# A change to a kernel

A Trainium2 kernel in raw Bass. Each change is traced through the code before it is run; then its result is given, and at the end why.

## The inputs

From the reference program:

~~~python
kernel_name = 'mk_decoder_postln_d4_seqx_r4_c4b520'
~~~

The reference program's inputs, by name, type and shape:

~~~text
x: float32 [8, 256, 256]
ctx_1024: float32 [8, 77, 256]
L0_attn_qkv_w: float32 [256, 768]
L0_attn_qkv_b: float32 [768]
L0_attn_w1_write: float32 [256, 64]
L0_attn_w2_write: float32 [256, 64]
L0_attn_w1_read: float32 [256, 64]
L0_attn_w2_read: float32 [256, 64]
L0_attn_kv_geo_w: float32 [256, 512]
L0_attn_out_w: float32 [256, 256]
L0_attn_out_b: float32 [256]
L0_attn_kv_gate: float32 []
L0_attn_mem_scale: float32 [16]
L0_attn_decay_logits: float32 [16]
L0_xattn_ln1_w: float32 [256]
L0_xattn_ln1_b: float32 [256]
L0_xattn_ln2_w: float32 [256]
L0_xattn_ln2_b: float32 [256]
L0_xattn_Wq: float32 [256, 1024]
L0_xattn_Wkv: float32 [256, 2048]
L0_xattn_Wo: float32 [1024, 256]
L0_ffn_router_w: float32 [256, 8]
L0_ffn_w1: float32 [8, 256, 256]
L0_ffn_w2: float32 [8, 256, 256]
L0_ffn_shared_gate_up: float32 [256, 512]
L0_ffn_shared_down: float32 [256, 256]
L0_ffn_shared_gate_w: float32 [256, 1]
L1_attn_Wq: float32 [256, 256]
L1_attn_bq: float32 [256]
L1_attn_Wk: float32 [256, 256]
L1_attn_bk: float32 [256]
L1_attn_Wv: float32 [256, 256]
L1_attn_bv: float32 [256]
L1_xattn_ln1_g: float32 [256]
L1_xattn_ln1_b: float32 [256]
L1_xattn_ln2_g: float32 [256]
L1_xattn_ln2_b: float32 [256]
L1_xattn_Wq: float32 [256, 1024]
L1_xattn_Wkv: float32 [256, 2048]
L1_xattn_Wo: float32 [1024, 256]
L1_ffn_expert_sel: float32 [16, 256]
L1_ffn_keys: float32 [16, 256, 64]
L1_ffn_values: float32 [16, 64, 256]
L1_ffn_route_scale: float32 [1]
L2_attn_Wq_w: float32 [256, 256]
L2_attn_Wq_b: float32 [256]
L2_attn_Wk_w: float32 [256, 256]
L2_attn_Wk_b: float32 [256]
L2_attn_Wv_w: float32 [256, 256]
L2_attn_Wv_b: float32 [256]
L2_attn_Wo_w: float32 [256, 256]
L2_attn_Wo_b: float32 [256]
L2_xattn_Wq: float32 [256, 256]
L2_xattn_bq: float32 [256]
L2_xattn_Wk: float32 [256, 256]
L2_xattn_bk: float32 [256]
L2_xattn_Wv: float32 [256, 256]
L2_xattn_bv: float32 [256]
L2_xattn_Wp: float32 [256, 256]
L2_xattn_bp: float32 [256]
L2_ffn_rhs: float32 [256, 256]
L3_attn_W_in: float32 [1024, 256]
L3_attn_b_in: float32 [1024]
L3_attn_W_gate: float32 [512, 256]
L3_attn_b_gate: float32 [512]
L3_attn_W_out: float32 [256, 512]
L3_attn_b_out: float32 [256]
L3_attn_A_log: float32 [512, 16]
L3_attn_B_mat: float32 [512, 16]
L3_attn_C_mat: float32 [512, 16]
L3_attn_D_vec: float32 [512]
L3_xattn_Wq: float32 [256, 256]
L3_xattn_bq: float32 [256]
L3_xattn_Wk: float32 [256, 256]
L3_xattn_bk: float32 [256]
L3_xattn_Wv: float32 [256, 256]
L3_xattn_bv: float32 [256]
L3_xattn_Wo: float32 [256, 256]
L3_xattn_bo: float32 [256]
L3_ffn_gate_w: float32 [256, 8]
L3_ffn_w1: float32 [8, 256, 1024]
L3_ffn_w2: float32 [8, 1024, 256]
~~~

## The kernel

This version passes the check below. Parts that the changes do not touch are left out, as marked.

~~~python
from collections import namedtuple
from contextlib import ExitStack
import numpy as np
import concourse.bass as bass
from concourse import mybir
F32 = mybir.dt.float32
BF16 = mybir.dt.bfloat16
I32 = mybir.dt.int32
U32 = mybir.dt.uint32
ALU = mybir.AluOpType
ACT = mybir.ActivationFunctionType
AX = mybir.AxisListType
P = 128
B = 8
T = 256
# ... lines 16 to 19 left out
H = 16
# ... lines 21 to 23 left out
CTX = 77
EPS = 1e-5
MASKED = -1e30
BANK = 512
W_COLS = 9984
DH16 = D // H
HB = 64
# ... lines 31 to 47 left out
    at, out = 0, {}
# ... lines 49 to 52 left out
CONST = columns([("ident", 128), ("causal", 128), ("causal_t", 128), ("block", 128), ("tri", 128), ("ones", 128),
# ... lines 54 to 77 left out
def part(image, table, name, chunks=None):
    at, n = table[name]
    v = image[:, at:at + n]
    return v.rearrange("p (c n) -> p c n", c=chunks) if chunks else v
def tail_dve(nc, S, dve, meanwhile=None):
# ... lines 83 to 86 left out
        last = nc.vector.bn_aggr(S.mv[:, tt, :], S.bst[:, tt, :])
# ... lines 88 to 95 left out
        last = nc.vector.tensor_scalar(S.yn[:, tt, :], S.ysb[:, tt, :], S.mv[:, tt, 0:1], S.rstd[:, tt:tt + 1],
                                       ALU.subtract, ALU.mult)
# ... lines 98 to 119 left out
def tail_act(nc, S, act, slot, b):
# ... lines 121 to 123 left out
    nc.scalar.activation(S.x_t[:, :, bass.ds(b * T, T)],
                         S.O[:, slot, :].rearrange("p (c t) -> p c t", c=C), ACT.Copy).then_inc(S.o_free[slot], 1)
def pool_residual(nc, S, pool, b, bias=None):
# ... lines 127 to 135 left out
def dve_output(nc, S, dve, slot, meanwhile=None):
# ... lines 137 to 161 left out
def settle(engine, mark, total):
    engine.wait_ge(mark, total)
    engine.sem_inc(mark, -total)
def context_keys(nc, S, k, t):
    wk = part(S.arena[k % 2], PACK[k], "wk", C)
    for at, n in ((0, BANK), (BANK, B * CTX - BANK)):
# ... lines 168 to 171 left out
def cross16(nc, S, k, scale, first):
    W, TB, M = S.arena[k % 2], PACK[k], S.marks
    used = sum(n for _, n in TB.values())
    NK = B * CTX
    with ExitStack() as ctx:
        def sb(name, shape, dt=F32):
            return ctx.enter_context(nc.sbuf_tensor(f"{name}_{k}", shape, dt))
        v2 = W[:, used:used + B * H * 32].rearrange("p (b h m) -> p b h m", b=B, h=H)
        k_pad = W[:, used + B * H * 32:used + B * H * 32 + 4 * NK].rearrange("p (c n) -> p c n", c=4)
        prob_t = sb("prob_t", [P, C, 4, 2, T])
        k_nat = prob_t[:, 0, :, :, :].rearrange("p j s q -> p (j s q)")[:, 0:2 * NK].rearrange("p (t n) -> p t n", t=C)
# ... lines 183 to 185 left out
        rec = sb("rec", [P, C * T])
        attn_t = sb("attn_t", [P, 2, C, T])
        xres = sb("xres_own", [P, 2, TT, D])
        ysb = sb("ysb_own", [P, 2, TT, D])
# ... lines 190 to 198 stand in the diff
        @block.sync
        def _(sp):
# ... lines 201 to 217 left out
        def _(pe):
# ... lines 219 to 261 left out
            def scores_t(b, t):
# ... lines 263 to 270 left out
                for s in range(2):
                    for j in range(4):
                        last = nc.tensor.matmul(bank(j)[0:CTX, s * T:(s + 1) * T],
                                                k_pad[32 * j:32 * j + 17, 2 * t + s, b * CTX:(b + 1) * CTX],
                                                q_pad[32 * j:32 * j + 17, b % 3, 2 * t + s, :], start=True, stop=True)
                last.then_inc(M.st_full, 1)
            def product(b, t):
                pe.wait_ge(M.exp_done, 2 * b + t + 1)
                if t == 0:
# ... lines 280 to 294 stand in the diff
                pe.wait_ge(M.attn_ready, b + 1)
# ... lines 296 to 298 left out
                for tt in range(TT):
                    for t in range(C):
                        last = nc.tensor.matmul(y[:, tt * D:(tt + 1) * D], attn_t[:, b % 2, t, tt * P:(tt + 1) * P], wo[:, t, :],
# ... lines 302 to 358 left out
            settle(pe, M.neg_sb, B)
# ... lines 360 to 365 stand in the diff
        def _(act):
            bk_even, bk_odd = part(W, TB, "bk_even"), part(W, TB, "bk_odd")
            even, odd = part(S.const, CONST, "even"), part(S.const, CONST, "odd")
# ... lines 369 to 374 left out
            def exps(b, t):
                act.wait_ge(M.st_full, 2 * b + t + 1)
                nc.scalar.activation(prob_t[0:CTX, t, :, :, :].rearrange("p j s q -> p (j s q)"),
                                     S.R[0:CTX, :, :].rearrange("p a n -> p (a n)"), ACT.Exp).then_inc(M.exp_done, 1)
# ... lines 379 to 384 stand in the diff
                nc.scalar.activation(S.x_t[:, :, b * T:(b + 1) * T], y.rearrange("p (c t) -> p c t", c=C), ACT.Copy)\
                    .then_inc(M.xt_done, 1)
            act.wait_ge(S.weights_ready[k], 16)
            for t in range(C):
                act.wait_ge(M.k_full, t + 1)
                nc.scalar.activation(k_nat[:, t, :], S.R[:, t, 0:NK], ACT.Identity, bias=bk_odd[:, t:t + 1], scale=odd).then_inc(M.k_sb, 1)
            act.wait_ge(M.setup, 1)
            queries(0)
            for t in range(C):
# ... lines 394 to 399 stand in the diff
                    transposed(i - 4)
# ... lines 401 to 406 left out
            settle(act, M.setup, 1)
# ... lines 408 to 418 stand in the diff
                                        S.R[:].rearrange("p a (e n) -> p (a e) n", e=2)[:, :, 0:4 * CTX]
# ... lines 420 to 430 stand in the diff
                y = S_y if b < B - 1 else S_q
# ... lines 432 to 439 left out
            def normalised(b):
# ... lines 441 to 443 left out
                                                   rstd[:, b % 2, tt:tt + 1], ALU.subtract, ALU.mult)
# ... lines 445 to 455 stand in the diff
                    heads = S.O[0:CTX, pair % 2, :].rearrange("p (b g m) -> p b g m", b=2, m=32)[:, :, :, 16 * s:16 * s + 16]
                    bias = bv[0:CTX, :].rearrange("p (g m) -> p g m", m=32)[:, :, 16 * s:16 * s + 16]
                    for i in range(2):
                        last = nc.vector.tensor_tensor(v2[0:CTX, 2 * pair + i, s:H:2, 16 * s:16 * s + 16], heads[:, i, :, :], bias, ALU.add)
# ... lines 460 to 462 left out
            for i in range(B + 4):
# ... lines 464 to 477 left out
                if 0 <= i - 3 < B - 1:
# ... lines 479 to 485 stand in the diff
        @block.gpsimd
        def _(pool):
# ... lines 488 to 497 left out
            for b in range(B):
# ... lines 499 to 501 left out
                nc.gpsimd.tensor_tensor(rstd[:, b % 2, :], rstd[:, b % 2, :], part(S.const, CONST, "neg_half")[:, 0:TT], ALU.pow)\
# ... lines 503 to 506 left out
def causal16(nc, S, k, scale):
    W, TB, M = S.arena[k % 2], PACK[k], S.marks
    used = sum(n for _, n in TB.values())
    with ExitStack() as ctx:
        def sb(name, shape, dt=F32):
            return ctx.enter_context(nc.sbuf_tensor(f"{name}_{k}", shape, dt))
        q_pad = W[:, used:used + 3 * 4 * T].rearrange("p (b c n) -> p b c n", b=3, c=4)
        k_pad = W[:, used + 12 * T:used + 24 * T].rearrange("p (b c n) -> p b c n", b=3, c=4)
        prob_t = sb("prob_t", [P, 3, 4 * BANK])
        v2 = sb("v2", [P, 2, TT, H, 32])
# ... lines 517 to 519 left out
        rec = sb("rec", [P, C * T])
        attn_t = sb("attn_t", [P, 2, C, T])
# ... lines 522 to 526 left out
        ones2 = sb("ones2", [P, 2, 32])
        bq_s = sb("bq_s", [P, C])
        S_q, S_y, S_num, S_den = S.T[:, 0, :], S.T[:, 1, :], S.O[:, 0, :], S.O[:, 1, :]
        def bank(j):
            return S.R[:, j // 2, j % 2 * BANK:(j % 2 + 1) * BANK]
        def exps_of(kt, t, j, s):
            if kt == 0:
                return prob_t[:, t, j * BANK + s * T:j * BANK + (s + 1) * T]
            return prob_t[:, 2, j * BANK + (2 * t + s) * P:j * BANK + (2 * t + s + 1) * P]
# ... lines 536 to 558 left out
        def _(pe):
# ... lines 560 to 585 left out
            def scores(b, f):
# ... lines 587 to 604 left out
                for j in range(4):
                    last = nc.tensor.matmul(bank(j).rearrange("p (m n) -> p m n", m=m)[:, :, n - P:n], S.ident_b,
                                            causal.unsqueeze(1).to_broadcast([P, m, P]), start=False, stop=True,
                                            skip_group_check=True)
# ... lines 609 to 618 left out
            def scores_t(b, f):
# ... lines 620 to 625 left out
                kt = f // 2
                n = (TT - kt) * P
                for i, c in enumerate(range(4) if f == 2 else (2 * f, 2 * f + 1)):
                    for j in range(4):
                        nc.tensor.matmul(bank(j)[:, i * n:(i + 1) * n], k_pad[32 * j:32 * j + 17, b % 3, c, kt * P:(kt + 1) * P],
                                         q_pad[32 * j:32 * j + 17, b % 3, c, kt * P:T], start=(i == 0), stop=False,
                                         skip_group_check=True)
                m = BANK // n
                for j in range(4):
                    last = nc.tensor.matmul(bank(j).rearrange("p (m n) -> p m n", m=m)[:, :, 0:P], S.ident_b,
                                            causal_t.unsqueeze(1).to_broadcast([P, m, P]), start=False, stop=True,
                                            skip_group_check=True)
                last.then_inc(M.st_full, 1)
            def product(b, t, kt):
                if kt == 0:
                    pe.wait_ge(M.exp_done, 3 * b + t + 1)
                    if t == 0:
                        pe.wait_ge(M.v_sb, b + 1)
                        if b >= 1:
                            pe.wait_ge(M.attn_ready, b)
# ... lines 646 to 656 left out
                if kt == 1 and t == 1:
                    last.then_inc(M.pv_full, 1)
            def output(b):
                pe.wait_ge(M.attn_ready, b + 1)
# ... lines 661 to 751 left out
        def _(act):
            bk_even, bk_odd = part(W, TB, "bk_even"), part(W, TB, "bk_odd")
            even, odd = part(S.const, CONST, "even"), part(S.const, CONST, "odd")
# ... lines 755 to 770 left out
            def exps(b, f):
                act.wait_ge(M.st_full, 3 * b + f + 1)
                nc.scalar.activation(prob_t[:, f, :], S.R[:].rearrange("p a n -> p (a n)"), ACT.Exp).then_inc(M.exp_done, 1)
            def maxima(b):
                act.wait_ge(M.neg_full, b + 1)
                nc.scalar.activation(neg_t[:], S_y[0:H, 0:T], ACT.Copy).then_inc(M.neg_sb, 1)
# ... lines 777 to 807 left out
        def _(dve):
# ... lines 809 to 825 left out
            def quotient(b):
                dve.wait_ge(M.pv_full, b + 1)
                nc.vector.reciprocal(rec[:], S_den)
                dve.drain()
                nc.vector.tensor_tensor(attn_t[:, b % 2, :, :].rearrange("p c t -> p (c t)"), S_num, rec[:], ALU.mult)\
                    .then_inc(M.attn_ready, 1)
# ... lines 832 to 899 left out
def block16(nc, S, k, scale):
    W, TB, M = S.arena[k % 2], PACK[k], S.marks
    used = sum(n for _, n in TB.values())
    with ExitStack() as ctx:
        def sb(name, shape, dt=F32):
            return ctx.enter_context(nc.sbuf_tensor(f"{name}_{k}", shape, dt))
        q_pad = W[:, used:used + 3 * 4 * T].rearrange("p (b c n) -> p b c n", b=3, c=4)
        k_pad = W[:, used + 12 * T:used + 24 * T].rearrange("p (b c n) -> p b c n", b=3, c=4)
        prob_t = sb("prob_t", [P, 4, TT, 4, HB])
        v2 = sb("v2", [P, 3, TT, H, 32])
# ... lines 910 to 912 left out
        rec = sb("rec", [P, 2, T])
        attn_t = sb("attn_t", [P, 2, C, T])
        ones2 = sb("ones2", [P, 2, 32])
        bq_s = sb("bq_s", [P, C])
        S_q, S_y = S.T[:, 0, :], S.T[:, 1, :]
# ... lines 918 to 942 left out
        def _(pe):
# ... lines 944 to 1009 left out
            def product(b):
                pe.wait_ge(M.exp_done, b + 1)
                pe.wait_ge(M.v_sb, b + 1)
                if b >= 1:
                    pe.wait_ge(M.attn_ready, b)
                for t in range(C):
                    for qt in range(TT):
                        at = (t * TT + qt) * HB
                        for s in range(2):
                            for blk in range(2):
                                keys_of = slice(blk * HB, (blk + 1) * HB)
                                for j in range(4):
                                    nc.tensor.matmul(S.O[32 * j:32 * j + 32, blk, at:at + HB],
                                                     v2[keys_of, b % 3, qt, 8 * t + 2 * j + s, :],
                                                     prob_t[keys_of, j, qt, 2 * t + s, :], start=(s == 0), stop=(s == 1),
                                                     skip_group_check=True)
# ... lines 1026 to 1032 left out
                last.then_inc(M.pv_full, 1)
            def output(b):
                pe.wait_ge(M.attn_ready, b + 1)
# ... lines 1036 to 1098 left out
        def _(act):
            bk_even, bk_odd = part(W, TB, "bk_even"), part(W, TB, "bk_odd")
            even, odd = part(S.const, CONST, "even"), part(S.const, CONST, "odd")
# ... lines 1102 to 1121 left out
            def maxima(b):
                act.wait_ge(M.neg_full, b + 1)
                nc.scalar.activation(neg_t[:], S_y[0:H, 0:T], ACT.Copy).then_inc(M.neg_sb, 1)
# ... lines 1125 to 1149 left out
        def _(dve):
# ... lines 1151 to 1167 left out
            def quotient(b):
                dve.wait_ge(M.pv_full, b + 1)
# ... lines 1170 to 1175 left out
                last.then_inc(M.attn_ready, 1)
# ... lines 1177 to 1230 left out
def geometry16(nc, S, k, scale):
    W, TB, M = S.arena[k % 2], PACK[k], S.marks
# ... lines 1233 to 1237 left out
        at = [(i, name) for i in range(-AHEAD, B + 4) for name, of in jobs.items() if 0 <= i + of < B]
# ... lines 1239 to 1242 left out
    with ExitStack() as ctx:
        def sb(name, shape, dt=F32):
            return ctx.enter_context(nc.sbuf_tensor(f"{name}_{k}", shape, dt))
        v2 = W[:, used:used + 4 * TT * H * 32].rearrange("p (b t h m) -> p b t h m", b=4, t=TT, h=H)
# ... lines 1247 to 1264 left out
        prob_t = sb("prob_t", [P, 3, 4 * BANK])
# ... lines 1266 to 1271 left out
        rec = sb("rec", [P, C * T])
        attn_t = sb("attn_t", [P, 2, C, T])
        xres = sb("xres_own", [P, 2, TT, D])
        ysb = sb("ysb_own", [P, 2, TT, D])
# ... lines 1276 to 1284 stand in the diff
            if kt == 0:
                return prob_t[:, t, j * BANK + s * T:j * BANK + (s + 1) * T]
            return prob_t[:, 2, j * BANK + (2 * t + s) * P:j * BANK + (2 * t + s + 1) * P]
# ... lines 1288 to 1312 left out
        def _(pe):
# ... lines 1314 to 1402 left out
            def scores(b, f):
# ... lines 1404 to 1421 left out
                for j in range(4):
                    last = nc.tensor.matmul(bank(j).rearrange("p (m n) -> p m n", m=m)[:, :, n - P:n], S.ident_b,
                                            causal.unsqueeze(1).to_broadcast([P, m, P]), start=False, stop=True,
                                            skip_group_check=True)
# ... lines 1426 to 1432 left out
            def scores_t(b, f):
# ... lines 1434 to 1439 left out
                kt = f // 2
                n = (TT - kt) * P
                for i, c in enumerate(range(4) if f == 2 else (2 * f, 2 * f + 1)):
                    for j in range(4):
                        nc.tensor.matmul(bank(j)[:, i * n:(i + 1) * n], k_pad[32 * j:32 * j + 17, b % 3, c, kt * P:(kt + 1) * P],
                                         q_pad[32 * j:32 * j + 17, b % 3, c, kt * P:T], start=(i == 0), stop=False,
                                         skip_group_check=True)
                m = BANK // n
                for j in range(4):
                    last = nc.tensor.matmul(bank(j).rearrange("p (m n) -> p m n", m=m)[:, :, 0:P], S.ident_b,
                                            causal_t.unsqueeze(1).to_broadcast([P, m, P]), start=False, stop=True,
                                            skip_group_check=True)
                last.then_inc(M.st_full, 1)
            def product(b, t, kt):
                if kt == 0:
                    pe.wait_ge(M.exp_done, 3 * b + t + 1)
# ... lines 1456 to 1469 stand in the diff
                pe.wait_ge(M.attn_ready, b + 1)
                if b < B - 1:
# ... lines 1472 to 1475 left out
                for tt in range(TT):
                    for t in range(C):
                        last = nc.tensor.matmul(y[:, tt * D:(tt + 1) * D], attn_t[:, b % 2, t, tt * P:(tt + 1) * P], wo[:, t, :],
# ... lines 1479 to 1550 left out
            settle(pe, M.q_dma, 16 * B)
            settle(pe, M.max_done, 3 * B)
# ... lines 1553 to 1559 stand in the diff
            settle(pe, M.feat_ready, B)
            settle(pe, M.kg_ready, B)
        @block.scalar
        def _(act):
            even, odd = part(S.const, CONST, "even"), part(S.const, CONST, "odd")
# ... lines 1565 to 1571 left out
            def line_parts(i, w, tt):
                if (i, f"l{'wr'[w]}{tt}") in line_at:
                    line_full()
                    nc.scalar.activation(lines[:, tt, w, :], S_q[:, 0:384], ACT.Copy).then_inc(M.qb_done, 1)
            def geometric(i, tt):
                if tt == 0 and (i, "ng0") in mixed_at:
                    mixed_full()
                    nc.scalar.activation(geo[:, 0, :, :].rearrange("p a n -> p (a n)"), S_y, ACT.Copy).then_inc(M.yb_done, 1)
                if tt == 1 and (i, "ng1") in line_at:
                    line_full()
                    nc.scalar.activation(geo[:, 1, :, :].rearrange("p a n -> p (a n)"), S_q, ACT.Copy).then_inc(M.qb_done, 1)
# ... lines 1583 to 1586 left out
            def keys(i):
                if (i, "kt") in mixed_at:
# ... lines 1589 to 1592 left out
                    for t in range(C):
                        nc.scalar.activation(k_nat[:, t, :], S_y[:, t * T:(t + 1) * T], ACT.Identity, bias=even, scale=odd)
                    for t in range(C):
                        last = nc.scalar.activation(k_pad[:, b % 3, 2 * t, :], S_y[:, t * T:(t + 1) * T], ACT.Identity, bias=odd, scale=even)
# ... lines 1597 to 1606 left out
            def exps(b, f):
                act.wait_ge(M.st_full, 3 * b + f + 1)
                nc.scalar.activation(prob_t[:, f, :], S.R[:].rearrange("p a n -> p (a n)"), ACT.Exp).then_inc(M.exp_done, 1)
            def maxima(b):
# ... lines 1611 to 1622 stand in the diff
                nc.scalar.activation(S.x_t[:, :, b * T:(b + 1) * T], y.rearrange("p (c t) -> p c t", c=C), ACT.Copy)\
                    .then_inc(M.yb_done, 1)
# ... lines 1625 to 1627 left out
            act.wait_ge(M.setup, 1)
            for i in range(-AHEAD, B + 4):
# ... lines 1630 to 1637 stand in the diff
                    exps(i - 1, 0)
                line_parts(i, 0, 1)
# ... lines 1640 to 1649 left out
                geometric(i, 1)
            settle(act, M.setup, 1)
# ... lines 1652 to 1662 stand in the diff
                    dve.wait_ge(M.qd_full, from_line[0])
                    nc.vector.tensor_tensor(kv[:, tt, :, :].rearrange("p a n -> p (a n)"), S_q, part(W, TB, "nat_b"), ALU.add).then_inc(M.qb_done, 1)
            def unit_lines(b):
                dve.wait_ge(M.qb_done, done(LINE_JOBS, line_at, "lr1", b))
                flat = prods.rearrange("p t w n -> p (t w) n")
                halves = lines.rearrange("p t w n -> p (t w) n")
                nc.vector.tensor_tensor(flat, halves[:, :, 0:192], halves[:, :, 192:384], ALU.mult)
# ... lines 1670 to 1691 left out
            def gated(b):
# ... lines 1693 to 1704 left out
                for s in range(2):
                    for tt in range(TT):
                        last = nc.vector.tensor_tensor(
                            v2[:, b % 4, tt, s:H:2, 16 * s:16 * s + 16],
# ... lines 1709 to 1712 left out
            def maxima(b, f):
                dve.wait_ge(M.s_full, 3 * b + f + 1)
                n = P if f == 0 else T
                neg = neg_max[:, b % 2, min(f, 1), :].rearrange("p (j c) -> p j c", j=4)
                nc.vector.tensor_reduce(neg if f == 0 else neg[:, :, 2 * f - 2:2 * f],
# ... lines 1718 to 1733 stand in the diff
                dve.wait_ge(M.xres_ready, b + 1)
                y = S_y if b < B - 1 else S_q
# ... lines 1736 to 1744 left out
            def normalised(b):
                dve.wait_ge(M.rstd_ready, b + 1)
                for tt in range(TT):
                    last = nc.vector.tensor_scalar(S.x_nat[:, b * TT + tt, :], ysb[:, b % 2, tt, :], mv[:, b % 2, tt, 0:1],
                                                   rstd[:, b % 2, tt:tt + 1], ALU.subtract, ALU.mult)
# ... lines 1750 to 1756 stand in the diff
            nc.vector.tensor_scalar(lam_rows[:], lam_rows[:], 1.0, None, ALU.add)
            dve.drain()
            nc.vector.reciprocal(lam[:], lam[:])
            nc.vector.reciprocal(lam_rows[:], lam_rows[:])
            dve.drain()
            nc.vector.tensor_tensor(lam[:], lam[:], part(W, TB, "mem_scale"), ALU.mult)
# ... lines 1763 to 1768 stand in the diff
                if 0 <= i - 4 < B:
                    normalised(i - 4)
# ... lines 1771 to 1789 left out
            settle(dve, M.lam_exp, 1)
# ... lines 1791 to 1797 stand in the diff
        def _(pool):
            bo = part(W, TB, "bo")
# ... lines 1800 to 1835 left out
def perceiver(nc, S, k, contexts):
    W, TB, M = S.arena[k % 2], PACK[k], S.marks
    spare = S.arena[(k + 1) % 2]
    HP = H // 2
# ... lines 1840 to 1855 left out
        at = job_slot[name, b]
        return sum(on_act(slot) for slot in steady[:at + 1])
    def dves_until(b, name):
        at = job_slot[name, b]
        return sum(not on_act(slot) for slot in steady[:at + 1])
    with ExitStack() as ctx:
        def sb(name, shape, dt=F32):
            return ctx.enter_context(nc.sbuf_tensor(f"{name}_{k}", shape, dt))
        q_t = [spare[:, 0:HP * T].rearrange("p (h t) -> p h t", h=HP), sb("q_t", [P, HP, T])[:]]
        at = HP * T
# ... lines 1866 to 1878 left out
        prob_t = sb("prob_t", [P, 2, 2, 3, T])
        neg_max = sb("neg_max", [P, 2, 2])
        den = sb("den", [P, 2, 2])
        rec = sb("rec", [P, 2, 2])
        attn_t = sb("attn_t", [P, 2, HP, T])
# ... lines 1884 to 1893 left out
        def _(sp):
# ... lines 1895 to 1901 left out
            for b in range(B):
# ... lines 1903 to 1906 left out
                sp.dma_start(v[b % 2][0:CTX, 2, :], S.v_dram[b * CTX:(b + 1) * CTX, :]).then_inc(M.v_sb, 16)
# ... lines 1908 to 1910 left out
        def _(pe):
            wq, wkv, wo = part(W, TB, "wq", C), part(W, TB, "wkv", C), part(W, TB, "wo", XI // P)
            def job(name, b, bank):
# ... lines 1914 to 1951 left out
                elif name[0] == "o":
                    pe.wait_ge(M.attn_ready, HP * (b + 1))
# ... lines 1954 to 1971 left out
            def beside(b, hp, slot):
                if (b, hp, slot) in steady:
                    name, of = list(jobs(b, hp))[slot]
                    if slot == 1:
                        if b + hp >= 1:
                            pe.wait_ge(M.attn_ready, min(b * HP + hp, B * HP))
# ... lines 1978 to 2007 left out
            def product(m):
# ... lines 2009 to 2011 left out
                if m >= 1:
                    pe.wait_ge(M.attn_ready, m)
                bank_free(1)
                if hp == 0:
                    pe.wait_ge(M.v_sb, 16 * (b + 1))
                    pe.wait_ge(M.xa_done, acts_until(b, "v2"))
# ... lines 2018 to 2069 left out
        def _(act):
# ... lines 2071 to 2113 left out
            def evacuate(g):
                m, qt = g // TT, g % TT
                act.wait_ge(M.t_full, g + 1)
                nc.scalar.activation(prob_t[:, m % 2, 1, :, qt * P:(qt + 1) * P],
                                     S.T[:, 1, 0:3 * P].rearrange("p (c q) -> p c q", c=3), ACT.Copy).then_inc(M.pt_act, 1)
# ... lines 2119 to 2147 left out
        def _(dve):
# ... lines 2149 to 2178 left out
            def shares(g):
# ... lines 2180 to 2184 left out
            def attended(m):
                b, hp = m // HP, m % HP
                dve.wait_ge(M.o_full, m + 1)
                nc.vector.tensor_copy(attn_t[:, b % 2, hp, :], S_o[:, 0:T]).then_inc(M.attn_ready, 1)
# ... lines 2189 to 2308 left out
        last = nc.tensor.transpose(S.O[:, 0, i * P:(i + 1) * P], logits_t[:, i * P:(i + 1) * P], S.ident)
    last.then_inc(S.q_full, 1)
def act_logits(nc, S, act, logits_t):
    act.wait_ge(S.logits_full, 1)
    act.sem_inc(S.logits_full, -1)
    nc.scalar.activation(logits_t[:], S.T[:, 0, :], ACT.Copy).then_inc(S.logits_sb, 1)
# ... lines 2315 to 2344 left out
def moe_silu(nc, S, k):
    W, TB = S.arena[k % 2], PACK[k]
# ... lines 2347 to 2360 left out
    with ExitStack() as ctx:
        def sb(name, shape, dt=F32):
            return ctx.enter_context(nc.sbuf_tensor(f"{name}_{k}", shape, dt))
# ... lines 2364 to 2584 left out
        def _(act):
# ... lines 2586 to 2613 left out
            for i in range(NS + 1):
# ... lines 2615 to 2630 left out
                if i < NT:
                    nc.scalar.activation(weight[:, i, :], S.ident, ACT.Copy, scale=top[:, i, 1:2]).then_inc(G.weights_made, 1)
# ... lines 2633 to 2641 left out
            def turned(b):
                act.wait_ge(G.xt_new, b + 1)
                nc.scalar.activation(S.x_t[:, :, b * T:(b + 1) * T], banks[b].rearrange("p (c t) -> p c t", c=C), ACT.Copy).then_inc(G.xt_done, 1)
# ... lines 2645 to 2653 left out
        def _(dve):
# ... lines 2655 to 2792 left out
            def sums(q):
# ... lines 2794 to 2840 left out
def moe_relu(nc, S, k):
    W, TB, M = S.arena[k % 2], PACK[k], S.marks
# ... lines 2843 to 2846 left out
    with ExitStack() as ctx:
        def sb(name, shape, dt=F32):
            return ctx.enter_context(nc.sbuf_tensor(f"{name}_{k}", shape, dt))
# ... lines 2850 to 2951 left out
        def _(act):
# ... lines 2953 to 2960 left out
            for j, bank in enumerate(banks):
                act.wait_ge(M.k_full, j + 1)
                nc.scalar.activation(gate_t[:, j * BANK:(j + 1) * BANK], bank[0:64, :], ACT.Copy).then_inc(M.k_sb, 1)
            settle(act, M.k_full, len(banks))
            def spread(b, half):
# ... lines 2966 to 2968 left out
                nc.scalar.activation(gates[:, half, :, :], S.T[:], ACT.Copy).then_inc(M.kg_ready, 1)
# ... lines 2970 to 3080 left out
def int8_product(nc, S, k):
    W, TB, M = S.arena[k % 2], PACK[k], S.marks
    with ExitStack() as ctx:
        def sb(name, shape, dt=F32):
            return ctx.enter_context(nc.sbuf_tensor(f"{name}_{k}", shape, dt))
# ... lines 3086 to 3156 left out
        def _(act):
# ... lines 3158 to 3169 left out
            nc.scalar.activation(rhs_q[:].rearrange("p c n -> p (c n)"), S.O[:, 0, :], ACT.Copy).then_inc(M.k_sb, 1)
# ... lines 3171 to 3263 left out
def selective_scan(nc, S, k):
    W, TB, M = S.arena[k % 2], PACK[k], S.marks
# ... lines 3266 to 3270 left out
    with ExitStack() as ctx:
        def sb(name, shape, dt=F32):
            return ctx.enter_context(nc.sbuf_tensor(f"{name}_{k}", shape, dt))
# ... lines 3274 to 3280 left out
        odd = sb("odd", [P, BANK])
# ... lines 3282 to 3287 left out
        halves = sb("halves", [P, HB])
# ... lines 3289 to 3297 left out
        def sums(i, a):
# ... lines 3299 to 3304 left out
        def _(pe):
# ... lines 3306 to 3339 left out
            def swapped(i):
                pe.wait_ge(M.odd_sb, i + 1)
                nc.tensor.matmul(sums(i, 0), swap[:], odd[:], start=False, stop=True, skip_group_check=True).then_inc(M.pv_full, 1)
# ... lines 3343 to 3411 left out
        def _(act):
# ... lines 3413 to 3432 left out
            def odd_part(i):
                act.wait_ge(M.odd_full, i + 1)
                nc.scalar.activation(odd[:], sums(i, 1), ACT.Copy).then_inc(M.odd_sb, 1)
# ... lines 3436 to 3478 left out
        def _(dve):
# ... lines 3480 to 3490 left out
            def product(i):
                dve.wait_ge(M.pv_full, i + 1)
# ... lines 3493 to 3560 left out
def moe_capacity(nc, S, k, out):
    W, TB, M = S.arena[k % 2], PACK[k], S.marks
# ... lines 3563 to 3570 left out
    with ExitStack() as ctx:
        def sb(name, shape, dt=F32):
            return ctx.enter_context(nc.sbuf_tensor(f"{name}_{k}", shape, dt))
# ... lines 3574 to 3750 left out
        def _(act):
# ... lines 3752 to 3755 left out
            def transposes():
                for c in range(C):
                    act.wait_ge(S.at_full, 1)
                    act.sem_inc(S.at_full, -1)
                    nc.scalar.activation(xe_t[:, c, :], S.T[:, c, 0:CAP], ACT.Copy).then_inc(S.t_free[c], 1)
# ... lines 3761 to 3986 left out
def decoder(nc, dram, layers=range(12)):
    with ExitStack() as ctx:
        S = Shared()
        def sb(name, shape, dt=F32):
            return ctx.enter_context(nc.sbuf_tensor(name, shape, dt))
# ... lines 3992 to 3995 left out
        S.max_ready = sem("max_ready")
        S.p_ready = sem("p_ready")
        S.o_full = sem("o_full")
        S.q_full = sem("q_full")
        S.logits_full = sem("logits_full")
        S.logits_sb = sem("logits_sb")
        S.v_full = sem("v_full")
        S.v_full_act = sem("v_full_act")
        S.h_full = sem("h_full")
        S.h_full_up = sem("h_full_up")
        S.y_full = sem("y_full")
        S.at_full = sem("at_full")
        S.yt_full = sem("yt_full")
        S.ln_stat = sem("ln_stat")
        S.ln_rstd = sem("ln_rstd")
        S.yn_ready_pe = sem("yn_ready_pe")
        S.yn_ready_pool = sem("yn_ready_pool")
        S.yn_free = sem("yn_free")
        S.x_ready = sem("x_ready")
        S.xres_ready = sem("xres_ready")
        S.xres_free = sem("xres_free")
        S.xc_ready = sem("xc_ready")
        S.xc_free = sem("xc_free")
        S.setup_act = sem("setup_act")
        S.setup_dve = sem("setup_dve")
        S.hid_free = sem("hid_free")
        S.h_ready = sem("h_ready")
        S.sg_ready = sem("sg_ready")
        S.sh_ready = sem("sh_ready")
        S.to_ready = sem("to_ready")
        S.scattered = sem("scattered")
        S.ye_free = sem("ye_free")
        S.ye_ready = sem("ye_ready")
        S.out_stored = sem("out_stored")
        S.r_free = sems("r_free")
        S.t_free = sems("t_free")
        S.o_free = sems("o_free")
        S.ew_ready = sems("ew_ready")
        S.ew_free = sems("ew_free")
        S.fetched = sems("fetched", 4)
        S.sent = sems("sent")
        S.rows_fetched = sems("rows_fetched", 8)
        S.rows_sent = sems("rows_sent", 6)
        S.xe_free = sems("xe_free")
        S.weights_ready = sems("weights_ready", len(PACK))
        S.marks = Marks(*[sem(f"a_{name}") for name in Marks._fields])
        loaded = ctx.enter_context(nc.semaphore("loaded"))
        set_up = ctx.enter_context(nc.semaphore("set_up"))
        S.x_nat = sb("x_nat", [P, B * TT, D])
        S.x_pad = sb("x_t", [P, C, N + 1])
        S.x_t = S.x_pad[:, :, 0:N]
        S.ctx_t = sb("ctx_t", [P, C, B * CTX])
        S.ctx_hat = sb("ctx_hat", [P, C, B * CTX])
        S.const = sb("const", [P, sum(n for _, n in CONST.values())])
        S.masks = sb("masks", [P, 3, P], BF16)
        ident_b = sb("ident_b", [P, P], BF16)
        S.arena = [sb(f"arena{i}", [P, W_COLS]) for i in range(2)]
        S.xc = sb("xc", [P, C, 1 + T])
        S.xres = sb("xres", [P, TT, D])
        S.ysb = sb("ysb", [P, TT, D])
        S.yn = sb("yn", [P, TT, D])
        S.bst = sb("bst", [P, TT, 6])
        S.mv = sb("mv", [P, TT, 2])
        S.rstd = sb("rstd", [P, TT])
        S.ident = part(S.const, CONST, "ident")
        S.ident_b = ident_b[:]
        S.R = ctx.enter_context(nc.psum_tensor("R", [P, 2, 2 * BANK], F32))
        S.T = ctx.enter_context(nc.psum_tensor("T", [P, 2, BANK], F32))
        S.O = ctx.enter_context(nc.psum_tensor("O", [P, 2, BANK], F32))
        S.packs = [dram[f"pack{i}"] for i in range(len(PACK))]
        S.ctx_dram, S.w1_dram, S.w2_dram = dram["ctx"], dram["w1"], dram["w2"]
        S.xe_dram = nc.dram_tensor("slots_in", (E3 * CAP + N, D), F32, kind="Internal").ap()
        S.v_dram = nc.dram_tensor("context_values", (B * CTX, XI), F32, kind="Internal").ap()
        S.planes = nc.dram_tensor("planes", (2 * N, D), F32, kind="Internal").ap()
        with nc.Block() as block:
            @block.sync
            def _(sp):
                sp.dma_start(S.x_t[:], dram["x_t"].rearrange("(c p) n -> p c n", p=P)).then_inc(loaded, 16)
                sp.dma_start(S.const[:], dram["const"]).then_inc(loaded, 16)
# ... lines 4075 to 4117 left out
def pack_inputs(i):
# ... lines 4119 to 4131 left out
    even = np.arange(P)[:, None] // DH16 % 2 == 0
# ... lines 4133 to 4187 left out
    const = cat(np.eye(P), np.where(j <= p, 0, MASKED), np.where(p <= j, 0, MASKED), np.where(p // 64 == j // 64, 0, MASKED),
# ... lines 4189 to 4206 left out
~~~

## The check

Each version is built for the chip and then run in the instruction-level simulator with its race detector on. The run must end, and the outputs must be finite and agree with the reference within bounds. A version can fail by a data race, a semaphore race, a deadlock, NaN or inf, wrong values, a read of memory that it has not written, or a refusal by the build. The simulator fills memory that was never written with NaN and refuses most reads of bytes that still belong to an earlier tile.

## Change 1, to the kernel above

~~~diff
--- before.py
+++ after.py
@@ -190,9 +190,9 @@
         bst = sb("bst_own", [P, 2, TT, 6])
         mv = sb("mv_own", [P, 2, TT, 2])
         rstd = sb("rstd_own", [P, 2, TT])
-        ones2 = sb("ones2", [P, 2, 32])
+        own = sb("own", [P, 2, BANK])
         bq_s = sb("bq_s", [P, C])
-        S_q, S_y, S_num, S_den = S.T[:, 0, :], S.T[:, 1, :], S.O[:, 0, :], S.O[:, 1, :]
+        S_q, S_y, S_one, S_two = S.T[:, 0, :], S.T[:, 1, :], S.O[:, 0, :], S.O[:, 1, :]
         def bank(j):
             return S.R[:, j // 2, j % 2 * BANK:(j % 2 + 1) * BANK]
         block = ctx.enter_context(nc.Block())
@@ -280,15 +280,11 @@
                     if b == 0:
                         pe.wait_ge(M.v_sb, B // 2)
                     else:
-                        pe.wait_ge(M.attn_ready, b)
-                for s in range(2):
+                        pe.wait_ge(M.sums_read, b)
+                for s, sums in enumerate((S_one, S_two)):
                     for j in range(4):
-                        nc.tensor.matmul(S_num[32 * j:32 * j + 32, t * T:(t + 1) * T], v2[0:CTX, b, 8 * t + 2 * j + s, :],
-                                         prob_t[0:CTX, t, j, s, :], start=(s == 0), stop=(s == 1), skip_group_check=True)
-                for s in range(2):
-                    for j in range(4):
-                        last = nc.tensor.matmul(S_den[32 * j:32 * j + 32, t * T:(t + 1) * T], ones2[0:CTX, s, :],
-                                                prob_t[0:CTX, t, j, s, :], start=(s == 0), stop=(s == 1), skip_group_check=True)
+                        last = nc.tensor.matmul(sums[32 * j:32 * j + 32, t * T:(t + 1) * T], v2[0:CTX, b, 8 * t + 2 * j + s, :],
+                                                prob_t[0:CTX, t, j, s, :], start=True, stop=True, skip_group_check=True)
                 if t == 1:
                     last.then_inc(M.pv_full, 1)
             def output(b):
@@ -360,6 +356,7 @@
             settle(pe, M.neg_dma, 16 * B)
             settle(pe, M.exp_done, 2 * B)
             settle(pe, M.attn_ready, B)
+            settle(pe, M.sums_read, B)
             settle(pe, M.yn_ready, B)
             settle(pe, M.xt_done, B)
         @block.scalar
@@ -379,6 +376,12 @@
             def maxima(b):
                 act.wait_ge(M.neg_full, b + 1)
                 nc.scalar.activation(neg_t[:], S_q[0:H, 0:T], ACT.Copy).then_inc(M.neg_sb, 1)
+            def halves(b):
+                act.wait_ge(M.pv_full, b + 1)
+                if b >= 1:
+                    act.wait_ge(M.sums_read, b)
+                nc.scalar.activation(own[:, 0, :], S_one, ACT.Copy, scale=even)
+                nc.scalar.activation(own[:, 1, :], S_one, ACT.Copy, scale=odd).then_inc(M.halves_sb, 1)
             def transposed(b):
                 act.wait_ge(M.yt_full, b + 1)
                 y = S_y if b < B - 1 else S_q
@@ -394,6 +397,8 @@
                 nc.scalar.activation(k_pad[:, 2 * t, :], S.R[:, t, 0:NK], ACT.Identity, bias=bk_even[:, t:t + 1], scale=even)\
                     .then_inc(M.k_sb, 1)
             for i in range(B + 4):
+                if 0 <= i - 2 < B:
+                    halves(i - 2)
                 if i + 1 < B:
                     queries(i + 1)
                 if 0 <= i - 4 < B:
@@ -408,11 +413,13 @@
             settle(act, M.q_full, B)
             settle(act, M.k_full, C)
             settle(act, M.st_full, 2 * B)
+            settle(act, M.pv_full, B)
             settle(act, M.neg_full, B)
             settle(act, M.yt_full, B)
         @block.vector
         def _(dve):
             bv = part(W, TB, "bv")
+            even, odd = part(S.const, CONST, "even"), part(S.const, CONST, "odd")
             def maxima(b, qt):
                 dve.wait_ge(M.s_full, 2 * b + qt + 1)
                 nc.vector.tensor_reduce(neg_max[:, qt, :].rearrange("p (j c) -> p j c", j=4),
@@ -420,11 +427,16 @@
                                         .rearrange("p j (c n) -> p j c n", c=4), AX.X, ALU.max, negate=True)\
                     .then_inc(M.max_done, 1)
             def quotient(b):
-                dve.wait_ge(M.pv_full, b + 1)
-                nc.vector.reciprocal(rec[:], S_den)
-                dve.drain()
-                nc.vector.tensor_tensor(attn_t[:, b % 2, :, :].rearrange("p c t -> p (c t)"), S_num, rec[:], ALU.mult)\
-                    .then_inc(M.attn_ready, 1)
+                dve.wait_ge(M.halves_sb, b + 1)
+                shares = attn_t[:, b % 2, :, :].rearrange("p c t -> p (c t)")
+                nc.vector.scalar_tensor_tensor(rec[:], S_two, even, own[:, 1, :], ALU.mult, ALU.add)
+                nc.vector.scalar_tensor_tensor(shares, S_two, odd, own[:, 0, :], ALU.mult, ALU.add).then_inc(M.sums_read, 1)
+                dve.drain()
+                nc.vector.stream_shuffle(rec[:], rec[:], [(m + 16) % 32 for m in range(32)])
+                dve.drain()
+                nc.vector.reciprocal(rec[:], rec[:])
+                dve.drain()
+                nc.vector.tensor_tensor(shares, shares, rec[:], ALU.mult).then_inc(M.attn_ready, 1)
             def residual(b):
                 dve.wait_ge(M.y_full, b + 1)
                 dve.wait_ge(M.xres_ready, b + 1)
@@ -445,11 +457,7 @@
                 last.then_inc(M.yn_ready, 1)
             dve.wait_ge(S.weights_ready[k], 16)
             nc.vector.tensor_scalar(bq_s[:], part(W, TB, "bq"), scale, None, ALU.mult).then_inc(M.setup, 1)
-            nc.vector.memset(v2, 0.0)
-            nc.vector.memset(ones2[:], 0.0)
-            dve.drain()
-            for s in range(2):
-                nc.vector.memset(ones2[:, s, 16 * s:16 * s + 16], 1.0)
+            nc.vector.memset(v2, 1.0)
             def values(pair):
                 dve.wait_ge(M.v_full, pair + 1)
                 for s in range(2):
@@ -479,7 +487,7 @@
                     residual(i - 3)
             settle(dve, M.v_full, B // 2)
             settle(dve, M.s_full, 2 * B)
-            settle(dve, M.pv_full, B)
+            settle(dve, M.halves_sb, B)
             settle(dve, M.y_full, B)
             settle(dve, M.xres_ready, B)
             settle(dve, M.rstd_ready, B)
@@ -1276,9 +1284,9 @@
         bst = sb("bst_own", [P, 2, TT, 6])
         mv = sb("mv_own", [P, 2, TT, 2])
         rstd = sb("rstd_own", [P, 2, TT])
-        own = sb("own", [P, 2, BANK])
+        ones2 = sb("ones2", [P, 2, 32])
         bq_s = sb("bq_s", [P, C])
-        S_q, S_y, S_one, S_two = S.T[:, 0, :], S.T[:, 1, :], S.O[:, 0, :], S.O[:, 1, :]
+        S_q, S_y, S_num, S_den = S.T[:, 0, :], S.T[:, 1, :], S.O[:, 0, :], S.O[:, 1, :]
         def bank(j):
             return S.R[:, j // 2, j % 2 * BANK:(j % 2 + 1) * BANK]
         def exps_of(kt, t, j, s):
@@ -1456,14 +1464,18 @@
                     if t == 0:
                         pe.wait_ge(M.v_sb, b + 1)
                         if b >= 1:
-                            pe.wait_ge(M.sums_read, b)
+                            pe.wait_ge(M.attn_ready, b)
                 else:
                     pe.wait_ge(M.exp_done, 3 * b + 3)
                 at = slice(t * T + kt * P, (t + 1) * T)
-                for s, sums in enumerate((S_one, S_two)):
+                for s in range(2):
                     for j in range(4):
-                        last = nc.tensor.matmul(sums[32 * j:32 * j + 32, at], v2[:, b % 4, kt, 8 * t + 2 * j + s, :], exps_of(kt, t, j, s),
-                                                start=(t == 0 and kt == 0), stop=(kt == 1), skip_group_check=True)
+                        nc.tensor.matmul(S_num[32 * j:32 * j + 32, at], v2[:, b % 4, kt, 8 * t + 2 * j + s, :], exps_of(kt, t, j, s),
+                                         start=(t == 0 and kt == 0 and s == 0), stop=(kt == 1 and s == 1), skip_group_check=True)
+                for s in range(2):
+                    for j in range(4):
+                        last = nc.tensor.matmul(S_den[32 * j:32 * j + 32, at], ones2[:, s, :], exps_of(kt, t, j, s),
+                                                start=(t == 0 and kt == 0 and s == 0), stop=(kt == 1 and s == 1), skip_group_check=True)
                 if kt == 1 and t == 1:
                     last.then_inc(M.pv_full, 1)
             def output(b):
@@ -1553,7 +1565,6 @@
             settle(pe, M.neg_dma, 16 * B)
             settle(pe, M.exp_done, 3 * B)
             settle(pe, M.attn_ready, B)
-            settle(pe, M.sums_read, B)
             settle(pe, M.yn_ready, B)
             settle(pe, M.qb_done, len(line_at))
             settle(pe, M.yb_done, len(mixed_at))
@@ -1611,12 +1622,6 @@
                 mixed_full()
                 nc.scalar.activation(neg_t[:], S_y[0:H, 0:T], ACT.Copy).then_inc(M.yb_done, 1)
                 act.drain().then_inc(M.neg_sb, 1)
-            def halves(b):
-                act.wait_ge(M.pv_full, b + 1)
-                if b >= 1:
-                    act.wait_ge(M.sums_read, b)
-                nc.scalar.activation(own[:, 0, :], S_one, ACT.Copy, scale=even)
-                nc.scalar.activation(own[:, 1, :], S_one, ACT.Copy, scale=odd).then_inc(M.halves_sb, 1)
             def transposed(b):
                 mixed_full()
                 y = S_y if b < B - 1 else S_q
@@ -1630,8 +1635,6 @@
                 if 0 <= i - 1 < B:
                     maxima(i - 1)
                 line_parts(i, 0, 0)
-                if 0 <= i - 2 < B:
-                    halves(i - 2)
                 memory(i)
                 line_parts(i, 1, 0)
                 if 0 <= i - 1 < B:
@@ -1652,11 +1655,9 @@
             settle(act, M.qa_full, from_line[0])
             settle(act, M.ya_full, from_mixed[0])
             settle(act, M.st_full, 3 * B)
-            settle(act, M.pv_full, B)
         @block.vector
         def _(dve):
             from_mixed, from_line = [0], [0]
-            even, odd = part(S.const, CONST, "even"), part(S.const, CONST, "odd")
             def plain(i, tt):
                 if (i, f"nk{tt}") in line_at:
                     from_line[0] += 1
@@ -1718,16 +1719,11 @@
                                         S.R[:].rearrange("p a (e c n) -> p (a e) c n", e=2, n=n), AX.X, ALU.max, negate=True)\
                     .then_inc(M.max_done, 1)
             def quotient(b):
-                dve.wait_ge(M.halves_sb, b + 1)
-                shares = attn_t[:, b % 2, :, :].rearrange("p c t -> p (c t)")
-                nc.vector.scalar_tensor_tensor(rec[:], S_two, even, own[:, 1, :], ALU.mult, ALU.add)
-                nc.vector.scalar_tensor_tensor(shares, S_two, odd, own[:, 0, :], ALU.mult, ALU.add).then_inc(M.sums_read, 1)
-                dve.drain()
-                nc.vector.stream_shuffle(rec[:], rec[:], [(m + 16) % 32 for m in range(32)])
-                dve.drain()
-                nc.vector.reciprocal(rec[:], rec[:])
-                dve.drain()
-                nc.vector.tensor_tensor(shares, shares, rec[:], ALU.mult).then_inc(M.attn_ready, 1)
+                dve.wait_ge(M.pv_full, b + 1)
+                nc.vector.reciprocal(rec[:], S_den)
+                dve.drain()
+                nc.vector.tensor_tensor(attn_t[:, b % 2, :, :].rearrange("p c t -> p (c t)"), S_num, rec[:], ALU.mult)\
+                    .then_inc(M.attn_ready, 1)
             def residual(b):
                 from_mixed[0] += 1
                 dve.wait_ge(M.yd_full, from_mixed[0])
@@ -1750,7 +1746,8 @@
                 last.then_inc(M.yn_ready, 1)
             dve.wait_ge(S.weights_ready[k], 16)
             nc.vector.tensor_scalar(bq_s[:], part(W, TB, "bq"), scale, None, ALU.mult).then_inc(M.setup, 1)
-            nc.vector.memset(v2, 1.0)
+            nc.vector.memset(ones2[:], 0.0)
+            nc.vector.memset(v2, 0.0)
             nc.vector.memset(met, 0.0)
             dve.wait_ge(M.lam_exp, 1)
             nc.vector.tensor_scalar(lam[:], lam[:], 1.0, None, ALU.add)
@@ -1763,6 +1760,9 @@
             dve.drain()
             nc.vector.tensor_tensor(weigh[:], part(S.const, CONST, "sel").rearrange("p (j h) -> p j h", j=RT),
                                     lam[:].unsqueeze(1).to_broadcast([P, RT, H]), ALU.mult)
+            dve.drain()
+            for s in range(2):
+                nc.vector.memset(ones2[:, s, 16 * s:16 * s + 16], 1.0)
             for i in range(-AHEAD, B + 4):
                 if i == B + 2:
                     residual(B - 1)
@@ -1791,7 +1791,7 @@
             settle(dve, M.qd_full, from_line[0])
             settle(dve, M.yd_full, from_mixed[0])
             settle(dve, M.s_full, 3 * B)
-            settle(dve, M.halves_sb, B)
+            settle(dve, M.pv_full, B)
             settle(dve, M.xres_ready, B)
             settle(dve, M.rstd_ready, B)
         @block.gpsimd
~~~

### Trace

1. Hunks in order.
 - cross16 buffers: `ones2` becomes `own` [P,2,512]. The S.O banks are renamed S_one and S_two.
 - cross16 `product`: one matmul per (s, j) into bank s. Its wait becomes `M.sums_read`.
 - cross16 PE tail: adds `settle(pe, M.sums_read, B)`.
 - cross16 ACT: new `halves(b)`, called first in trip i = b+2. ACT settles `pv_full`.
 - cross16 DVE: `even`/`odd` defined. `quotient` uses two scalar_tensor_tensor, a shuffle, a reciprocal and a multiply. v2 is set to 1.0, and the ones2 memsets and a drain go away. DVE settles `halves_sb`.
 - geometry16: the reverse of all this. `ones2` returns, with S_num/S_den, the `attn_ready` wait, no `halves`, v2 set to 0.0, ones2 set after a new drain, and DVE settling `pv_full`.

2. cross16 arithmetic. Does 1.0 in v2 yield the denominators in the right rows? `v2[0:CTX, 2 * pair + i, s:H:2, 16 * s:16 * s + 16]` receives values. The other 16 columns stay 1.0. For s=0, S_one holds the even head's numerator in rows 32j..32j+15 and its sum in rows 32j+16..32j+31. For s=1, S_two holds the odd head's sum in the low 16 rows and its numerator in the high 16. `own[:,0]` = S_one*even keeps the even numerators, and `own[:,1]` = S_one*odd keeps the even sums. `rec` = S_two*even + own[:,1] has odd sums low and even sums high, and the shuffle by 16 puts each under its own numerator. `shares` = S_two*odd + own[:,0] has both numerators. The quotient is the same as before.

3. PSUM flags in cross16. Each matmul is `start=True, stop=True` on [32 rows, 256 columns]. At t=1 the start clears the bits of the bank in that quadrant, but not the data of columns 0..255. Nothing accumulates afterwards, so t=0's values survive.

4. Reuse of S_one and S_two in cross16.
 - b=0: PE waits v_sb = 4, so the DVE reads of S.O by `values` are over.
 - b=1: PE waits sums_read >= 1. That increment sits on the second scalar_tensor_tensor of quotient(0), which waited halves_sb >= 1, which ACT raised after both reads of S_one. Both banks are therefore read before PE rewrites them.
 - b=7: sums_read >= 7, likewise.
 - ACT reads bank S_one while DVE may read only S_two, a different bank. DVE's read of S_two follows pv_full through ACT's halves_sb.

5. `own` reuse. halves(b) waits sums_read >= b, set after quotient(b-1) read both parts. The increment is on the later of the two DVE instructions; the earlier reads own[:,1]. DVE is a strict FIFO queue, and the increment is attached to an engine instruction on it. The old cross16 leaned on the same property: `memset(ones2[:, s, ...], 1.0)` had no increment, and PE was released by a later `v_sb`.

6. DVE chain inside quotient. rec is written, drained, shuffled in place, drained, inverted, drained, then multiplied. `shares` is written before the first drain and read after the third. Every same-engine read after write has a drain. attn_t[b%2] against output(b-2) still depends on PE having issued that output before product(b); the PE loop is left out, but DVE's start still follows pv_full of b.

7. Semaphores at the end.
 - pv_full: only ACT waits on it, and ACT settles it.
 - halves_sb: DVE waits and settles.
 - sums_read: both ACT and PE wait, and PE clears at 8. Reaching 8 needs halves(7), which comes after ACT's last wait (>= 7), so the clear is ordered.
 - In geometry16, pv_full is waited on and settled by DVE alone.
 - The values return to 0 for the next layer.

8. Deadlock through `halves` at the head of trip i? halves(i-2) needs product(i-2), which needs exps(i-2,1). If those exps stand in trip i-1 or before, they are already issued. The PE order is left out, so whether PE waits for queries(i+1) before product(i-2) cannot be read. halves(b) waits on sums_read b, which is quotient(b-1), whose own wait is on halves(b-1). No printed line forms a cycle.

9. The removed drain in cross16. Before: memset v2, memset ones2, `dve.drain()`, ones2 halves, then `values`. Now `nc.vector.memset(v2, 1.0)` is followed by the bodies of `values`, which write parts of v2. The three lines left out after the tensor_tensor hold at least the v_sb increment; a drain there cannot be excluded. `dve.wait_ge(M.v_full, pair + 1)` does not show the memset complete. Is write after write on one engine a race? The measured hazard in the Trainium skill's VectorE page is a same-engine read after write. Both writes here start at partition 0 and pass through one FIFO pipeline, and step 5 shows later completion already covering earlier writes in passing code. Even so, geometry16 puts a drain before its overlapping ones2 memset, so this remains the open risk.

10. Legality. `scale=even` takes a [P,1] operand on ACT, the form already used in `scale=odd`. Each scalar_tensor_tensor has one PSUM tensor (S_two) and one SBUF tensor (own), within the limit of one PSUM input. `even` lies in SBUF at the same start quadrant. `const`'s even/odd are loaded at the start.

11. Space. cross16 gains 4096-256 bytes per partition. Its printed prob_t is 16 KiB against geometry16's 24 KiB, where the same `own` sat beside the same xres/ysb. The full total cannot be formed.

12. geometry16 product. `start` is true only at t=0, kt=0, s=0 in each bank and quadrant. The t=0 s=1 matmul finds its bits set and adds. The t=1 kt=0 s=0 matmul finds columns 256.. clear and overwrites. kt=1 adds on columns t*T+128... ones2 is zero in the other half, so numerator and sum line up. v2 of 0.0 makes s=0 and s=1 add disjoint rows. PE's next product waits attn_ready b, after DVE read both banks.

13. ones2 in geometry16: the memset of 0.0 is followed by several drains, the last directly before the 1.0 memsets. PE reads after v_sb, raised by later DVE work. The removed ACT waits guarded only `own`.

14. Weighing. Values, flags, bank handover and settles close. The riskiest new access is the S_one rewrite by product(b), closed by `pe.wait_ge(M.sums_read, b)`. The undrained v2 overwrite after the memset is the main doubt, as a possible race, followed by the unseen PE order. A pass is the likelier forecast.

Verdict before the run: it passes the check (chance of passing: 66 in 100).

### Result

The version failed with a data race.

~~~text
RaceCondition: Single-core race (core 0)
WRITE(arena1) without proper synchronization with prior op WRITE(arena1) which is DVE instruction #2474, but this WRITE is only synchronized with DVE instructions through #2472.
Prior Instruction I-24304 : DVE Memset out=[dt.float32@arena1_set+2568:[[9984, 128], [1, 4096]]] mode=Const constant=1065353216 
Current Instruction I-24306 : DVE TensorTensor wait:S[a_v_full]>=1 out=[dt.float32@arena1_set+2568:[[9984, 77], [64, 8], [1, 16]]] in=[dt.float32@O_set:[[1024, 77], [32, 8], [1, 16]], dt.float32@arena1_set+2052:[[9984, 77], [32, 8], [1, 16]]] op=AluOpType.add 
~~~

## Trying a fix

Step 9 named it: the prior write, DVE instruction #2474, is `nc.vector.memset(v2, 1.0)` (constant 1065353216 is 1.0); the current write is the first `values` add. Synchronization reaches only #2472, as `v_full` orders PE, not the memset. The removed `dve.drain()` must return.

~~~diff
--- before.py
+++ after.py
@@ -459,4 +459,5 @@
             nc.vector.tensor_scalar(bq_s[:], part(W, TB, "bq"), scale, None, ALU.mult).then_inc(M.setup, 1)
             nc.vector.memset(v2, 1.0)
+            dve.drain()
             def values(pair):
                 dve.wait_ge(M.v_full, pair + 1)
~~~

The drain completes the fill of 1.0 before any body of `values` overwrites part of v2, as the old drain did. It adds no semaphore count and no space. In geometry16 the ones2 and v2 fills already have drains behind them. What could still show is a fault hidden by this early stop, chiefly the place of `halves` in cross16's ACT loop against the unprinted PE order. A pass is likely. Chance of passing: 87 in 100.

The patched version passed the check.

The pass confirms that the drain orders the fill of `v2` before the adds of `values`; the patched version was not run on a chip. It cures the fault and keeps the whole change. "must return" is too strong: an increment on the memset, awaited by DVE before the first add, would also supply the order.

## Why change 1 failed

The deciding rule comes from the message: the checker wants overlapping writes on the Vector engine ordered explicitly, and queue order is not enough. Before the change, the drain that served `ones2` covered `v2` too. The Trainium skill's VectorE page reports stale same-engine reads after writes and says that the pipeline flush is no visibility fence; whether these two writes would do harm on a chip is unclear (not run).

The trace in hindsight. Step 9 picked the right pair, then played the risk down because both writes "pass through one FIFO pipeline", though it left the risk open.

It also leaned on step 5, where an increment on a later instruction releases another engine. Here the only printed wait between the two writes is the one on `v_full`, and by the message it does not reach the memset; no drain stands there either.

The printed code pointed the other way. The old cross16 had `dve.drain()` between `memset(ones2[:], 0.0)` and the overlapping 1.0 memsets, and geometry16 has several drains between its `v2` memset and the loop. Step 9 cited geometry16's drain before the `ones2` overwrite, and step 14 named the pair as the main doubt and still forecast a pass. The possible drain that step 9 looked for after the tensor_tensor could not have protected the first tensor_tensor if it stood in the body of `values`.

The bytes in step 11 and the bank handover in step 4 hold on recount, and the pass of the patched version bears out the handover. It also answers the doubt in step 8 about the unseen PE order: the run ended. The last sentence of step 13 is inexact: of the ACT waits removed from geometry16, `act.wait_ge(M.pv_full, b + 1)` guarded the read of `S_one`, not `own`; that read went away with `halves`, so no fault follows.

To carry over. When a buffer is removed together with its initialisation and a `drain()`, list every other buffer written before that drain and touched again after it. For this checker, two overlapping writes on one Vector queue need an explicit order; a wait for another engine that stands between them gives it only if the awaited increment is itself ordered after the first write.
